# Two-layer perceiver: cross-attention, causal self-attention, routed feed-forward layers

A Trainium2 kernel in raw Bass, and a series of changes to it. Each change is traced through the code, then its result is given.

Each engine runs its own instruction stream, and explicit semaphores with running counts order the streams across two layers. In `cross`, the Tensor engine scores head pairs twice: once for the row maxima that the Vector engine takes, and once with the negated maxima folded into `q_exp` so that the Scalar engine can apply `Exp`. Keys are split into three bf16 parts that pass through a DRAM scratch tensor and come back through the ring `kpair`. In `self_attention`, the scores are computed, their maxima negated into `s_neg`, and the scores recomputed with the key on the partition axis, masked, shifted and exponentiated into `s_sb`, which `values` multiplies with `v32`. All eight PSUM banks are reused from stage to stage, so semaphore counts must also keep two engines off the same bank.

## The inputs

The reference program's inputs, by name, type and shape:

~~~text
x: float32 [2, 128, 128]
ctx_1024: float32 [2, 2048, 128]
mask_Bx1xSxS2_ff0: float32 [2, 1, 128, 2048]
L0_xattn_wq: float32 [128, 16, 8]
L0_xattn_wk: float32 [128, 16, 8]
L0_xattn_wv: float32 [128, 16, 8]
L0_xattn_wo: float32 [16, 8, 128]
L0_attn_W_dq: float32 [64, 128]
L0_attn_W_uq: float32 [128, 64]
L0_attn_W_dkv: float32 [64, 128]
L0_attn_W_uk: float32 [128, 64]
L0_attn_W_uv: float32 [128, 64]
L0_attn_W_o: float32 [128, 128]
L0_ffn_W: float32 [8, 128, 128]
L0_ffn_b: float32 [8, 128]
L0_ffn_logits: float32 [8]
L0_ffn_u: float32 [8]
L1_xattn_Wq: float32 [128, 128]
L1_xattn_Wk: float32 [128, 128]
L1_xattn_Wv: float32 [128, 128]
L1_xattn_Wo: float32 [128, 128]
L1_xattn_bo: float32 [128]
L1_attn_attn_w: float32 [384, 128]
L1_attn_attn_b: float32 [384]
L1_attn_out_w: float32 [128, 128]
L1_attn_out_b: float32 [128]
L1_ffn_router_weight: float32 [16, 128]
L1_ffn_e_bias: float32 [16]
L1_ffn_gate_w: float32 [16, 64, 128]
L1_ffn_up_w: float32 [16, 64, 128]
L1_ffn_down_w: float32 [16, 128, 64]
L1_ffn_sh_gate_w: float32 [128, 128]
L1_ffn_sh_up_w: float32 [128, 128]
L1_ffn_sh_down_w: float32 [128, 128]
~~~

## The kernel

This version passes the check below. Parts that the changes do not touch are left out, as marked.

~~~python
from contextlib import ExitStack
import numpy as np
import concourse.bass as bass
from concourse import mybir
F32 = mybir.dt.float32
BF16 = mybir.dt.bfloat16
U16 = mybir.dt.uint16
U32 = mybir.dt.uint32
I32 = mybir.dt.int32
ALU = mybir.AluOpType
ACT = mybir.ActivationFunctionType
AX = mybir.AxisListType
P = 128
B = 2
H = 16
HD = P // H
SK = 2048
NP = H // 2
NN = NP * B
KB = SK // P
PARTS = 3
SLOTS = [(0, 0), (0, 1), (0, 2), (1, 0), (1, 1), (2, 0)]
K_TIMES = [sum(kp == part for kp, _ in SLOTS) for part in range(PARTS)]
K_LOADS = 2 * PARTS
K_BASE = [sum(K_TIMES[:part]) * HD for part in range(PARTS)]
HR = len(SLOTS) * HD
HOFF = 64
VW = HD + 1
VP = 32
Q_BANK = (0, 1, 4, 5)
WARM = 36
RAMP_BANK = (4, 5, 7, 4)
U = 4
E = 16
FB = E * 64 // P
FB1 = FB + 1
GROUPS = 4
SCALE = float(HD) ** -0.5
BIG = 3.0e38
BIGHALF = 2.0e38
EPS = 1e-5
ROUTED_SCALE = 2.5
PK_A = dict(x=0, wk0=256, ident=384, wq0=512, wv0=640, wo0=768)
PK_A1_W = 512
PK_A_W = 896
PK_B = dict(wk1=0, wv1=128, wq1=256, wo1=384, w_oT=512, w_uv=640, w_uk=704, aq=768, ak=896, av=1024,
            aoT=1152, router=1280, hsel=1296, qsel=1300, sel_o=1304, bq=1322, bk=1323,
            fill=1324, nfill=1325, upper=1326)
PK_B_W = 1454
PK_C = dict(w_dq=0, w_uqT=128, w_dkv=256)
PK_C_W = 384
PK_R = dict(u=0, logits=8, bo1=16, bv=144, bout=272, ebias=400, ones=416)
PK_R_W = 544
PK_M = dict(gate=0, up=1152, down=2304)
PK_M_W = 3456
K1_BANK = (0, 1, 2, 3)
S_BANK = ((4, 5, 6, 7), (0, 1, 2, 3))
PV_BANK = (4, 0)
BACK_BANK = (5, 1)
SUF_BANK = 6
def perceiver_kernel(nc, packA, packB, packC, packR, packM, ffnW, ffnb, mask, ctxT, selq_d, rep_d, cm_d, out):
    with ExitStack() as ctx:
        def sb(name, shape, dt=F32):
            return ctx.enter_context(nc.sbuf_tensor(name, shape, dt))
        sems = {}
        def S(name):
            if name not in sems:
                sems[name] = ctx.enter_context(nc.semaphore(name))
            return sems[name]
        bank = ctx.enter_context(nc.psum_tensor("bank", [P, 8, 512], F32))
        kscr = nc.dram_tensor("k_scratch", (2, B, PARTS, H, HD, SK), BF16, kind="Internal").ap()
        wA = sb("wA", [P, PK_A_W])
        wB = sb("wB", [P, PK_B_W])
        wC = sb("wC", [64, PK_C_W])
        wR = sb("wR", [1, PK_R_W])
        wM = sb("wM", [P, PK_M_W])
        ctxT_s = sb("ctxT_s", [P, B * SK])
        mask_s = sb("mask_s", [P, B, SK])
        selq = sb("selq", [P, 2 * PARTS * P], BF16)
        rep = sb("rep", [PARTS * E, FB * P], BF16)
        ident_b = sb("ident_b", [P, P], BF16)
        cm = sb("cm", [P, 2, 4, P], BF16)
        kparts = sb("kparts", [P, PARTS, B * SK], BF16)
        k_rest = [sb(f"k_rest{i}", [P, 512]) for i in range(4)]
        v_all = [sb(f"v_all{l}", [P, B, KB, H, VW]) for l in range(2)]
        kpair = [sb(f"kpair{i}", [P, SK], BF16) for i in range(U)]
        q_rows = sb("q_rows", [P, NP, B * P], BF16)
        q_rest = sb("q_rest", [P, B * P])
        q_parts = sb("q_parts", [P, PARTS, B * P], BF16)
        q_exp = [sb(f"q_exp{i}", [P, P], BF16) for i in range(2)]
        mx = [sb(f"mx{i}", [P, 4, 2]) for i in range(2)]
# ... lines 92 to 161 left out
        def A_(k, w=P):
            return wA[:, PK_A[k]:PK_A[k] + w]
        def B_(k, w=P):
            return wB[:, PK_B[k]:PK_B[k] + w]
        def C_(k):
            return wC[:, PK_C[k]:PK_C[k] + P]
        def R_(k, w=P):
            return wR[0:1, PK_R[k]:PK_R[k] + w]
# ... lines 170 to 172 left out
        WK = [A_("wk0"), B_("wk1")]
        WV = [A_("wv0"), B_("wv1")]
        WQ = [A_("wq0"), B_("wq1")]
        WO = [A_("wo0"), B_("wo1")]
        def heads_ps(b):
            return bank[:, 7 - b, 256:256 + H * 9].rearrange("p (h c) -> p h c", c=9)
        def s_max_of(b):
            v = s_neg[:, b, :].rearrange("p (j r) -> p j r", j=4)[:, :, 0:P]
            return v.rearrange("p j (g r) -> p g j r", r=32)[:, :, :, 0]
        def r_bank(k):
            return 2 if k % 2 else 7
        def k_bank(l, c):
            return K1_BANK[c] if l else 4 + c
        def v_bank(l, c):
            return 7 - c % 2 if l else 2 + c % 2
# ... lines 188 to 196 left out
        def _(sp):
            sp.dma_start(wA[:, 0:PK_A1_W], packA[:, 0:PK_A1_W]).then_inc(S("in_A"), 16)
            sp.dma_start(ctxT_s[:, 0:1024], ctxT[:, 0:1024]).then_inc(S("in_ctx0"), 16)
            sp.dma_start(wA[:, PK_A1_W:PK_A_W], packA[:, PK_A1_W:PK_A_W]).then_inc(S("in_A2"), 16)
            sp.dma_start(ctxT_s[:, 1024:2048], ctxT[:, 1024:2048]).then_inc(S("in_ctx1"), 16)
            sp.dma_start(selq[:, :].bitcast(U16), selq_d).then_inc(S("in_selq"), 16)
            for c in range(2, 4):
                sp.dma_start(ctxT_s[:, c * 1024:(c + 1) * 1024], ctxT[:, c * 1024:(c + 1) * 1024]) \
                    .then_inc(S(f"in_ctx{c}"), 16)
            for b in range(B):
                sp.dma_start(mask_s[:, b, :], mask[b, 0, :, :]).then_inc(S(f"in_mask{b}"), 16)
            def store_k(l, b, half):
                sp.wait_ge(S("k_low"), 8 * l + 4 * b + 2 * half + 2)
                t = half * SK // 2
                for kp in range(PARTS):
                    sp.dma_start(kscr[l, b, kp, :, :, t:t + SK // 2],
                                 kparts[:, kp, b * SK + t:b * SK + t + SK // 2]).then_inc(S(f"k_stored{b}"), 16)
            def load_k(l, p, b, u):
                for a in range(2):
                    load_head(sp, l, p, b, u, a)
            def cross_k(l, n):
                if n % NP == 0:
                    sp.wait_ge(S(f"k_stored{n // NP}"), 16 * 2 * PARTS * (l + 1))
                if l or n >= U:
                    sp.wait_ge(S("b_done"), 8 * (NN * l + n - U + 1))
                load_k(l, n % NP, n // NP, n % U)
            for half in range(2):
                store_k(0, 0, half)
            sp.wait_ge(S("k_stored0"), 16 * 2 * PARTS)
            sp.wait_ge(S("k_ones"), U)
            load_head(sp, 0, 0, 0, 0, 0)
            for n in range(1, 3):
                cross_k(0, n)
            sp.dma_start(wB[:, :], packB).then_inc(S("in_B"), 16)
            for n in range(3, 6):
                cross_k(0, n)
            for half in range(2):
                store_k(0, 1, half)
                cross_k(0, 6 + half)
            sp.dma_start(biases[:, :, :].rearrange("p k d -> p (k d)"),
                         packR[0:1, PK_R["bo1"]:PK_R["bo1"] + 3 * P].to_broadcast([P, 3 * P])).then_inc(S("in_bias"), 16)
            sp.dma_start(wC[:, :], packC).then_inc(S("in_C"), 16)
            for n in range(8, NN):
                cross_k(0, n)
            sp.dma_start(wM[:, :], packM).then_inc(S("in_M"), 16)
            sp.dma_start(rep[:, :].bitcast(U16), rep_d).then_inc(S("in_M"), 16)
            sp.dma_start(cm[:, :, :, :].rearrange("p t c k -> p (t c k)").bitcast(U16), cm_d).then_inc(S("in_M"), 16)
            sp.wait_ge(S("idx"), 1)
            idx = sp.value_load(gidx[0:1, 0:1], min_val=0, max_val=7)
            sp.dma_start(wsel[:, :], ffnW[bass.ds(idx, 1), :, :]).then_inc(S("in_sel"), 16)
            sp.dma_start(bsel[:, :], ffnb[bass.ds(idx, 1), :].to_broadcast([P, P])).then_inc(S("in_sel"), 16)
            for half in range(2):
                store_k(1, 0, half)
            for n in range(6):
                cross_k(1, n)
            for half in range(2):
                store_k(1, 1, half)
                cross_k(1, 6 + half)
            for n in range(8, NN):
                cross_k(1, n)
            sp.wait_ge(S("y_ready"), 2)
            sp.dma_start(out.rearrange("b t d -> t b d"), x).then_inc(S("out_done"), 16)
            sp.wait_ge(S("out_done"), 16)
        @block.gpsimd
        def _(pool):
            pool.memset(mhalf[:, :], -0.5).then_inc(S("mhalf"), 1)
            two_ones = float(np.array([0x3F80, 0x3F80], np.uint16).view(np.float32)[0])
            for i in range(U):
                pool.memset(kpair[i][:, :].bitcast(F32), two_ones).then_inc(S("k_ones"), 1)
            def norm(ph):
                pool.wait_ge(S(f"{ph}_var"), 1)
                pool.tensor_tensor(y0[:, :], ve[:, :], mhalf[:, :], ALU.pow).then_inc(S(f"{ph}_y0"), 1)
# ... lines 269 to 273 left out
            def split_k(l, i):
# ... lines 275 to 278 left out
                if l and i == 0:
                    pool.wait_ge(S("k_stored1"), 16 * 2 * PARTS)
                pool.tensor_copy(kparts[:, 0, cols], s_sb[:, i, :]).then_inc(S("k_pool"), 1)
                pool.wait_ge(S("k_pool"), done + 1)
                pool.tensor_tensor(k_rest[i][:, :], s_sb[:, i, :], kparts[:, 0, cols], ALU.subtract) \
# ... lines 284 to 289 left out
            def cross(l):
                g0 = NN * l
                for n in range(NN):
                    g = g0 + n
                    m3 = m_rows[n % 2][:, :].rearrange("q (a r) -> q a r", a=2)
                    pool.wait_ge(S("neg_done"), g + 1)
                    if g >= 2:
                        pool.wait_ge(S("qe_rows"), g - 1)
                    pool.tensor_copy(m3[:, :, HR], negm[n % 2][:, :]).then_inc(S("m_high"), 1)
                    pool.wait_ge(S("m_high"), g + 1)
                    pool.tensor_tensor(m3[:, :, HR + 1], negm[n % 2][:, :], m3[:, :, HR], ALU.subtract) \
                        .then_inc(S("m_rows"), 1)
                    if n < 4:
                        split_k(l, n)
            def self_attention(l):
                if l:
                    pool.wait_ge(S("v32"), 2)
                    pool.wait_ge(S("in_bias"), 16)
                    v = v32[:, :, :, 0:HD]
                    bias = biases[:, 1, :].rearrange("p (h d) -> p h d", h=H).unsqueeze(1)
                    pool.tensor_tensor(v, v, bias.to_broadcast([P, B, H, HD]), ALU.add).then_inc(S("v_biased"), 1)
                pool.wait_ge(S("q_s"), l + 1)
                for b in range(B):
                    pool.tensor_tensor(qexp[:, b, :, :], q_s[:, b, :].unsqueeze(1).to_broadcast([P, 4, P]),
                                       B_("hsel", 4).unsqueeze(2).to_broadcast([P, 4, P]), ALU.mult) \
                        .then_inc(S("qexp"), 1)
            pool.wait_ge(S("mhalf"), 1)
            norm("n0")
            pool.wait_ge(S("in_A"), 16)
            pool.tensor_copy(ident_b[:, :], ident).then_inc(S("idents"), 1)
            for c in range(4):
                prep_k(0, c)
            pool.wait_ge(S("m_zero"), 2)
            cross(0)
            for c in range(4):
                prep_k(1, c)
# ... lines 326 to 343 left out
        def _(act):
            act.dma_start(wR[:, :], packR).then_inc(S("in_R"), 16)
            chain = [0]
            def link(ins):
                chain[0] += 1
                ins.then_inc(S("act_link"), 1)
                act.wait_ge(S("act_link"), chain[0])
            def copy(dst, src, scale=1.0):
                return act.activation(dst, src, ACT.Copy, scale=scale)
# ... lines 353 to 357 left out
            def stage_k(l, i):
                act.wait_ge(S("k_ramp"), 4 * l + i + 1)
                copy(s_sb[:, i, :], bank[:, RAMP_BANK[i], :]).then_inc(S("k_staged"), 1)
            def prep_v(l, c):
                act.wait_ge(S("v_proj"), 4 * l + c + 1)
                copy(v_all[l][:, 0, c * 4:c * 4 + 4, :, 0:HD],
                     bank[:, v_bank(l, c), :].rearrange("p (k h d) -> p k h d", k=4, h=H)).then_inc(S("v_copied"), 1)
            def side_v(l, i):
                act.wait_ge(S("v_side"), 8 * l + i + 1)
                copy(v_all[l][:, 1, 2 * i:2 * i + 2, :, 0:HD],
                     bank[:, 6, 256:512].rearrange("p (k h d) -> p k h d", k=2, h=H)).then_inc(S("v_sided"), 1)
            def norm(ph):
                act.wait_ge(S(f"{ph}_xnTp"), 1)
                copy(xnT[:, :], bank[:, 0, 0:256]).then_inc(S(f"{ph}_xnT"), 1)
            def query(l):
                act.wait_ge(S("q_proj"), l + 1)
                copy(q_parts[:, 0, :], bank[:, 1, 0:256], SCALE).then_inc(S("q_high"), 1)
            def cross(l):
                g0 = NN * l
                def put_rows(k):
                    act.wait_ge(S("q_placed"), l + 1)
                    copy(q_rows[:, 2 * k:2 * k + 2, :], bank[:, Q_BANK[k], :].rearrange("p (i q) -> p i q", i=2)) \
                        .then_inc(S("q_rows"), 1)
                def put_qe(n):
                    act.wait_ge(S("qe_rows"), g0 + n + 1)
                    copy(q_exp[n % 2][:, :], bank[:, 6, 0:P]).then_inc(S("qe_put"), 1)
                def take_o(n):
                    act.wait_ge(S("pv_done"), 4 * (g0 + n + 1))
                    copy(o_sb[n % 2][:, :], bank[:, 7, 0:P]).then_inc(S("o_taken"), 1)
                def exp_unit(n, j):
                    act.wait_ge(S("b_done"), 8 * (g0 + n) + j + 1)
                    if j % 2 == 0 and 4 * (g0 + n) + j // 2 >= 2:
                        act.wait_ge(S("pv_done"), 4 * (g0 + n) + j // 2 - 1)
                    act.activation(probs[:, j % 4, :], bank[:, 4 + j % 2, :], ACT.Exp).then_inc(S("exp_done"), 1)
                k1_after = {(14, 7): 0, (15, 2): 1, (15, 4): 2, (15, 6): 3}
                for k in range(2):
                    put_rows(k)
                if l == 0:
                    act.wait_ge(S("gum_sum"), 1)
                    act.activation(gum[:, 33:34], gum[:, 32:33], ACT.Ln).then_inc(S("gum_lse"), 1)
                    act.wait_ge(S("gum_lse"), 1)
                    act.activation(gum[:, 62:63], gum[:, 33:34], ACT.Exp, scale=-1.0)
                for i in range(4):
                    stage_k(l, i)
                put_qe(0)
                for n in range(NN):
                    for j in range(8):
                        exp_unit(n, j)
                        if j == 1 and n:
                            take_o(n - 1)
                        if j == 3 and n < NP:
                            side_v(l, n)
                        if j == 5 and n + 1 < NN:
                            put_qe(n + 1)
                        if l == 0 and (n, j) in k1_after:
                            prep_k(1, k1_after[n, j])
                take_o(NN - 1)
                act.wait_ge(S("oT_p"), l + 1)
                copy(oT[:, :], bank[:, 0, 0:256]).then_inc(S("oT"), 1)
            def self_attention(l):
# ... lines 418 to 431 left out
                def exp_fill(b):
                    act.wait_ge(S("s_neg"), 2 * l + b + 1)
                    act.activation(e_fill[:, b, :].rearrange("p (g j) -> p g j", g=4),
                                   s_max_of(b), ACT.Exp,
                                   bias=B_("fill", 1)).then_inc(S("e_fill"), 1)
                def exp_group(b, g):
                    act.wait_ge(S("st_done"), 8 * l + 4 * b + g + 1)
                    act.activation(s_sb[:, 4 * b + g, :], bank[:, S_BANK[b][g], :], ACT.Exp).then_inc(S("s_exp"), 1)
                def flat(b):
                    act.wait_ge(S("pv_self"), 8 * l + 4 * b + 4)
                    copy(o_flat[:, b, :], bank[:, PV_BANK[b], :]).then_inc(S("o_flat"), 1)
                act.wait_ge(S("neg_t"), 2 * l + 1)
                copy(s_row[:, 0, :, :].rearrange("p j q -> p (j q)"), bank[:, S_BANK[0][3], :]).then_inc(S("s_row"), 1)
                if l:
                    exp_fill(0)
# ... lines 447 to 492 left out
            def tanh(f):
                act.wait_ge(S("f_done"), f + 1)
                act.activation(f_t[:, f, :], bank[:, 3 + f % 4, 0:256], ACT.Tanh, scale=0.5) \
                    .then_inc(S("f_tanh"), 1)
# ... lines 497 to 507 left out
        def _(dve):
            chain = [0]
            def link(ins):
                chain[0] += 1
                ins.then_inc(S("dve_link"), 1)
                dve.wait_ge(S("dve_link"), chain[0])
            V = nc.vector
# ... lines 515 to 533 left out
            def norm(ph, before=None, after=None):
                for b in range(B):
                    last = V.bn_stats(st[:, b, :], x[:, b, :])
                link(last)
                for b in range(B):
                    last = V.bn_aggr(mv[:, b, :], st[:, b, :])
                link(last)
                V.tensor_scalar(ve[:, :], mv[:, :, 1], EPS, None, ALU.add).then_inc(S(f"{ph}_var"), 1)
                if before:
                    before()
                dve.wait_ge(S(f"{ph}_y0"), 1)
                link(V.scalar_tensor_tensor(yt[:, :], y0[:, :], -0.5, y0[:, :], ALU.mult, ALU.mult))
                link(V.tensor_tensor(yt[:, :], ve[:, :], yt[:, :], ALU.mult))
                link(V.scalar_tensor_tensor(rstd[:, :], yt[:, :], 1.5, y0[:, :], ALU.add, ALU.mult))
                for b in range(B):
                    V.tensor_scalar(xn[:, b, :], x[:, b, :], mv[:, b, 0:1], rstd[:, b:b + 1],
                                    ALU.subtract, ALU.mult).then_inc(S(f"{ph}_xn"), 1)
                if after:
                    after()
# ... lines 553 to 565 left out
                V.tensor_tensor(q_parts[:, 2, :], q_rest[:, :], q_parts[:, 1, :], ALU.subtract) \
                    .then_inc(S("q_split"), 1)
            def choose():
                dve.wait_ge(S("gum_lse"), 1)
                link(V.tensor_scalar(gum[:, 36:44], gum[:, 16:24], gum[:, 33:34], None, ALU.subtract))
                dve.wait_ge(S("gum_ln"), 1)
                link(V.tensor_tensor(gum[:, 44:52], gum[:, 36:44], gum[:, 8:16], ALU.subtract))
                link(V.max(gum[:, 52:60], gum[:, 44:52]))
                V.max_index(gidx[:, :], gum[:, 52:60], gum[:, 44:52]).then_inc(S("idx"), 1)
            def cross(l):
                g0 = NN * l
                def put_rows(k):
                    dve.wait_ge(S("q_placed"), l + 1)
                    V.tensor_copy(q_rows[:, 2 * k:2 * k + 2, :],
                                  bank[:, Q_BANK[k], :].rearrange("p (i q) -> p i q", i=2)).then_inc(S("q_rows2"), 1)
                def maxima(n, w):
                    dve.wait_ge(S("a_done"), 4 * (g0 + n) + w + 1)
                    V.tensor_reduce(mx[n % 2][:, w, :], bank[:, 2 * (w % 2):2 * (w % 2) + 2, :], AX.X, ALU.max) \
                        .then_inc(S("max_done"), 1)
                def negate(n):
                    dve.wait_ge(S("max_done"), 4 * (g0 + n + 1))
                    if g0 + n >= 2:
                        dve.wait_ge(S("m_rows"), g0 + n - 1)
                    V.tensor_reduce(negm[n % 2][:, :], mx[n % 2][:, :, :].rearrange("p w a -> p a w"), AX.X, ALU.max,
                                    negate=True).then_inc(S("neg_done"), 1)
                def divide():
                    dve.wait_ge(S("o_heads"), g0 + NN)
                    for b in range(B):
                        V.reciprocal(o_rec[:, b, :], heads_ps(b)[:, :, HD]).then_inc(S("o_rec"), 1)
                    for b in range(B):
                        dve.wait_ge(S("o_rec"), B * l + b + 1)
                        V.tensor_tensor(onorm[:, b, :].rearrange("p (h d) -> p h d", h=H), heads_ps(b)[:, :, 0:HD],
                                        o_rec[:, b, :].unsqueeze(2).to_broadcast([P, H, HD]), ALU.mult) \
                            .then_inc(S("o_div"), 1)
                for k in range(2, 4):
                    put_rows(k)
                for w in range(4):
                    maxima(0, w)
                for w in range(2):
                    maxima(1, w)
                    if w == 0:
                        negate(0)
                for n in range(NN):
                    if n + 1 < NN:
                        maxima(n + 1, 2)
                        maxima(n + 1, 3)
                    elif l == 0:
                        prep_k(1, 1)
                        prep_k(1, 2)
                    if n + 1 < NN:
                        negate(n + 1)
                    if l == 0 and n == 2:
                        choose()
                    if n + 2 < NN:
                        maxima(n + 2, 0)
                        maxima(n + 2, 1)
                    elif l == 0:
                        prep_k(1, 0 if n + 1 < NN else 3)
                divide()
                if l == 0:
                    fold(1)
                for b in range(B):
                    dve.wait_ge(S("o_out"), 2 * l + b + 1)
                    last = V.tensor_tensor(x[:, b, :], bank[:, 1 + b, 0:P], x[:, b, :], ALU.add)
                link(last)
            def self_attention(l, within=None):
                heads4 = B_("hsel", 4).unsqueeze(2).to_broadcast([P, 4, P])
                def expand_k(b):
                    dve.wait_ge(S("k_s"), l + 1)
# ... lines 635 to 670 left out
                dve.wait_ge(S("neg_t"), 2 * l + 2)
                V.tensor_copy(s_row[:, 1, :, :].rearrange("p j q -> p (j q)"), bank[:, S_BANK[1][3], :]).then_inc(S("s_row"), 1)
                if within:
                    within()
# ... lines 675 to 687 left out
            def gum_sum():
                dve.wait_ge(S("gum_exp"), 1)
                V.tensor_reduce(gum[:, 32:33], gum[:, 24:32], AX.X, ALU.add).then_inc(S("gum_sum"), 1)
# ... lines 691 to 693 left out
                prep_k(0, c)
            query(0)
            dve.wait_ge(S("in_mask0"), 16)
            V.tensor_scalar(s_sb[:, 4:8, :].rearrange("p w n -> p (w n)"), mask_s[:, 0, :], 0.0, None, ALU.not_equal,
                            ALU.add, accum_out=flag_f[:, 0:1])
            dve.wait_ge(S("mask1_sum"), 1)
            V.tensor_scalar(flag_f[:, 2:3], flag_f[:, 1:2], 0.0, None, ALU.not_equal).then_inc(S("flag_rows"), 1)
            dve.wait_ge(S("flag_sum"), 1)
            V.tensor_copy(flag_i[:, :], bank[0:1, 7, 0:1]).then_inc(S("flag"), 1)
            cross(0)
            def add_bias(bias, ready):
                ready()
                link(V.tensor_tensor(x[:, :, :], x[:, :, :], bias.unsqueeze(1).to_broadcast([P, B, P]), ALU.add))
            def n1_before():
                fold(2)
            def n1_after():
                fold(3)
            norm("n1", n1_before, n1_after)
            self_attention(0)
# ... lines 713 to 728 left out
            link(V.tensor_tensor(r_scb[:, :, :], r_sc[:, :, :],
                                 bank[:, 1, 64:64 + E].unsqueeze(1).to_broadcast([P, B, E]), ALU.add))
            g4 = r_scb[:, :, :].rearrange("p b (g k) -> p (b g) k", k=4)
            V.tensor_tensor(r_six[:, :, 0:3], g4[:, :, 0:3], g4[:, :, 1:4], ALU.add)
# ... lines 733 to 783 left out
        def _(pe):
            T = nc.tensor
            def mm(out_, lhsT, rhs, start=True, stop=True, **kw):
                return T.matmul(out_, lhsT=lhsT, rhs=rhs, start=start, stop=stop, **kw)
            def prep_k(l, c):
                if l == 0:
                    pe.wait_ge(S(f"in_ctx{c // 2}"), 16)
                mm(bank[:, k_bank(l, c), :], WK[l], ctxT_s[:, c * 512:(c + 1) * 512]).then_inc(S("k_proj"), 1)
            def ramp_k(l, i):
                if l == 0:
                    pe.wait_ge(S(f"in_ctx{2 + i // 2}"), 16)
                if i == 3:
                    pe.wait_ge(S("k_staged"), 4 * l + 1)
                mm(bank[:, RAMP_BANK[i], :], WK[l], ctxT_s[:, (4 + i) * 512:(5 + i) * 512]).then_inc(S("k_ramp"), 1)
            def v_tile(out_, l, t):
                return mm(out_, ctxT_s[:, t * P:(t + 1) * P], WV[l])
            def prep_v(l, c):
                if c >= 2:
                    pe.wait_ge(S("v_copied"), 4 * l + c - 1)
                for i in range(4):
                    last = v_tile(bank[:, v_bank(l, c), i * P:(i + 1) * P], l, 4 * c + i)
                last.then_inc(S("v_proj"), 1)
            def side_v(l, i):
                for t in range(2):
                    last = v_tile(bank[:, 6, 256 + t * P:256 + (t + 1) * P], l, KB + 2 * i + t)
                last.then_inc(S("v_side"), 1)
# ... lines 810 to 814 left out
            def norm(ph):
                transpose_xn(ph)
                pe.wait_ge(S(f"{ph}_xnT"), 1)
            def query(l):
                mm(bank[:, 1, 0:256], WQ[l], xnT[:, :]).then_inc(S("q_proj"), 1)
            def place_q():
                for i in range(2):
                    for s in range(PARTS):
                        for g in range(4):
                            r = slice(32 * g, 32 * g + 32)
                            o = (i * PARTS + s) * P
                            last = mm(bank[:, Q_BANK[g], i * 256:(i + 1) * 256], selq[r, o:o + P],
                                      q_parts[r, s, :], start=(s == 0), stop=(s == PARTS - 1))
                last.then_inc(S("q_placed"), 1)
            def cross(l, masked):
                g0 = NN * l
                def put_exp(n):
                    pe.wait_ge(S("m_rows"), g0 + n + 1)
                    if g0 + n:
                        pe.wait_ge(S("qe_put"), g0 + n)
                    mm(bank[:, 6, 0:P], m_rows[n % 2][:, :], ident_b[:, :], stop=False)
                    mm(bank[:, 6, 0:P], ident_b[:, :], q_rows[:, n % NP, (n // NP) * P:(n // NP + 1) * P], start=False) \
                        .then_inc(S("qe_rows"), 1)
# ... lines 838 to 842 left out
                def a_head(n, w, a):
                    rows, keys = slice(a * HOFF, (a + 1) * HOFF), slice(w * 512, (w + 1) * 512)
                    o = bank[:, 2 * (w % 2) + a, :]
                    last = mm(o, q_rows[rows, n % NP, (n // NP) * P:(n // NP + 1) * P], kpair[n % U][rows, keys],
                              stop=not masked)
                    if masked:
                        last = mm(o, ident, mask_s[:, n // NP, keys], start=False)
                    return last
                def b_unit(n, j):
                    k, a = j // 2, j % 2
                    rows = slice(a * HOFF, (a + 1) * HOFF)
                    if j == 0:
                        pe.wait_ge(S("qe_put"), g0 + n + 1)
                    if n == 0 and j == 0:
                        pe.wait_ge(S("k_staged"), 4 * (l + 1))
                    if 8 * (g0 + n) + j >= 2:
                        pe.wait_ge(S("exp_done"), 8 * (g0 + n) + j - 1)
                    for t in range(4):
                        c = 4 * k + t
                        o = bank[:, 4 + j % 2, t * P:(t + 1) * P]
                        last = mm(o, kpair[n % U][rows, c * P:(c + 1) * P], q_exp[n % 2][rows, :], stop=not masked)
                        if masked:
                            last = mm(o, mask_s[:, n // NP, c * P:(c + 1) * P], ident, start=False)
                    last.then_inc(S("b_done"), 1)
                def pv_group(n, k):
                    if k == 0 and g0 + n:
                        pe.wait_ge(S("o_taken"), g0 + n)
                    pe.wait_ge(S("exp_done"), 8 * (g0 + n) + 2 * k + 2)
                    if n == NP and k == 0:
                        pe.wait_ge(S("v_sided"), 8 * (l + 1))
                    for t in range(4):
                        for a in range(2):
                            row = (2 * a + t % 2) * 32
                            last = mm(bank[row:row + VW, 7, 0:P], v_all[l][:, n // NP, 4 * k + t, n % NP * 2 + a, :],
                                      probs[:, 2 * (k % 2) + a, t * P:(t + 1) * P],
                                      start=(k == 0 and t < 2), stop=(k == KB // 4 - 1 and t >= 2))
                    last.then_inc(S("pv_done"), 1)
                def heads(n):
                    pe.wait_ge(S("o_taken"), g0 + n + 1)
                    mm(heads_ps(n // NP)[:, n % NP * 2:n % NP * 2 + 2, :], o_sb[n % 2][:, :], sel_o) \
                        .then_inc(S("o_heads"), 1)
                k1_at = {(14, 3): 0, (15, 0): 1, (15, 1): 2, (15, 2): 3}
                pe.wait_ge(S("q_rows"), 2 * (l + 1))
                pe.wait_ge(S("q_rows2"), 2 * (l + 1))
                for i, (n, w) in enumerate([(0, 0), (0, 1), (0, 2), (0, 3), (1, 0), (1, 1)]):
                    a_ready(n, w)
                    a_head(n, w, 0)
                    a_head(n, w, 1).then_inc(S("a_done"), 1)
                    if 1 <= i < 5:
                        ramp_k(l, i - 1)
                put_exp(0)
                if l == 0:
                    pe.wait_ge(S("in_B"), 16)
                for n in range(NN):
                    for k in range(4):
                        an, aw = (n + 1, 2 + k) if k < 2 else (n + 2, k - 2)
                        if k == 3 and n < NP:
                            pe.wait_ge(S("v_sided"), 8 * l + n + 1)
                        if k == 3 and n + 1 < NN:
                            put_exp(n + 1)
                        b_unit(n, 2 * k)
                        if an < NN:
                            a_ready(an, aw)
                            a_head(an, aw, 1)
                            a_head(an, aw, 0).then_inc(S("a_done"), 1)
                        b_unit(n, 2 * k + 1)
                        if k == 0 and n < NP:
                            side_v(l, n)
                        if k == 1 and n:
                            heads(n - 1)
                        if l == 0 and (n, k) in k1_at:
                            if n + 1 < NN:
                                pe.wait_ge(S("max_done"), 4 * NN)
                            prep_k(1, k1_at[n, k])
                        if k:
                            pv_group(n, k - 1)
                        elif n:
# ... lines 920 to 922 left out
            def cross_out(l):
# ... lines 924 to 930 left out
                if l == 0:
                    pe.wait_ge(S("in_B"), 16)
                    pe.wait_ge(S("in_C"), 16)
                    mm(bank[:, 4, 0:P], C_("w_dq"), C_("w_uqT"))
# ... lines 935 to 944 left out
            def self_attention(l):
# ... lines 946 to 951 left out
                    pe.wait_ge(S("k_rest1"), 4 + 4)
                for b in range(B):
                    last = mm(bank[:, 3, b * P:(b + 1) * P], xnT[:, b * P:(b + 1) * P], wv)
                last.then_inc(S("v_self"), 1)
                if l == 0:
                    pe.wait_ge(S("v_copied"), 6)
                    pe.wait_ge(S("in_M"), 48)
                def group(g):
                    return slice(32 * g, 32 * g + 32)
                def mask(b, t, groups):
                    for c in range(4):
                        for g in groups:
                            mm(bank[group(c), S_BANK[b][g], :].rearrange("p (j k) -> p j k", j=4),
                               ident_b[group(g), group(g)], cm[group(g), t, c, :].unsqueeze(1).to_broadcast([32, 4, P]),
                               stop=False)
                def scores(b):
                    if b:
                        pe.wait_ge(S("q_s"), l + 1)
                        pe.wait_ge(S("v32"), l + 1)
                    mask(b, 0, range(4))
                    pe.wait_ge(S("q_s"), l + 1)
                    pe.wait_ge(S("kexp"), 2 * l + b + 1)
                    for g in range(4):
                        last = mm(bank[:, S_BANK[b][g], :], q_s[group(g), b, :],
                                  kexp[group(g), b, :, :].rearrange("p j k -> p (j k)"), start=False)
                    last.then_inc(S("sa_done"), 1)
                def neg_rows(b):
                    pe.wait_ge(S("s_neg"), 2 * l + b + 1)
                    for j in range(4):
                        last = T.transpose(bank[:, S_BANK[b][3], j * P:(j + 1) * P],
                                           s_neg[:, b, j * P:(j + 1) * P], ident)
                    last.then_inc(S("neg_t"), 1)
                def turned(b):
                    pe.wait_ge(S("k_s"), l + 1)
                    pe.wait_ge(S("qexp"), 2 * l + b + 1)
                    mask(b, 1, range(3))
                    for g in range(4):
                        if g == 3:
                            pe.wait_ge(S("s_row"), 2 * l + b + 1)
                            mask(b, 1, range(3, 4))
                        mm(bank[:, S_BANK[b][g], :], k_s[group(g), b, :],
                           qexp[group(g), b, :, :].rearrange("p j q -> p (j q)"), start=False, stop=False)
                def subtract(b):
                    for g in range(4):
                        mm(bank[:, S_BANK[b][g], :], ones_sq[group(g), :],
                           s_row[group(g), b, :, :].rearrange("p j q -> p (j q)"), start=False)                             .then_inc(S("st_done"), 1)
                def values(b, g):
                    if g == 0 and b == 0:
                        pe.wait_ge(S("v_biased"), 1) if l else pe.wait_ge(S("v32"), 1)
                    pe.wait_ge(S("s_exp"), 8 * l + 4 * b + g + 1)
                    for t in range(4):
                        last = mm(bank[t * 32:(t + 1) * 32, PV_BANK[b], g * P:(g + 1) * P], v32[:, b, 4 * g + t, :],
                                  s_sb[:, 4 * b + g, t * P:(t + 1) * P])
                    last.then_inc(S("pv_self"), 1)
                def back(b):
                    pe.wait_ge(S("o_flat"), 2 * l + b + 1)
                    for g in range(4):
                        last = T.transpose(bank[:, BACK_BANK[b], g * P:(g + 1) * P], o_flat[:, b, g * P:(g + 1) * P], ident)
                    last.then_inc(S("o_back"), 1)
# ... lines 1011 to 1055 left out
            mm(bank[0:1, 7, 0:1], flag_f[:, 0:1], ones_col, stop=False)
            mm(bank[0:1, 7, 0:1], flag_f[:, 2:3], ones_col, start=False).then_inc(S("flag_sum"), 1)
            pe.wait_ge(S("flag"), 1)
            pe.wait_ge(S("m_zero"), 2)
# ... lines 1060 to 1093 left out
            mm(bank[:, 1, 64:64 + E], ones_row, R_("ebias", E)).then_inc(S("r_logits"), 1)
            pe.wait_ge(S("in_M"), 48)
            def inner(f):
                if f >= 4:
# ... lines 1098 to 1130 left out
            for f in range(3, FB):
                down(f, False, False)
            last = down(FB, False, True)
            last.then_inc(S("down_done"), 1)
def constants():
    one = np.uint16(0x3F80)
    selq = np.zeros((P, 2, PARTS, P), np.uint16)
    for h in range(H):
        for kp, qp in SLOTS:
            for d in range(HD):
                selq[h * HD + d, h // 2 % 2, qp, (h % 2) * HOFF + K_BASE[kp] + d * K_TIMES[kp] + qp] = one
    sel_o = np.zeros((P, 2, 9), np.float32)
    for t in range(4):
        for c in range(VW):
            sel_o[t * 32 + c, t // 2, c] = 1.0
    hsel = np.zeros((P, 4), np.float32)
    qsel = np.zeros((P, 4), np.float32)
    for h in range(H):
        hsel[h * HD:(h + 1) * HD, h % 4] = 1.0
        qsel[h * HD:(h + 1) * HD, h // 4] = SCALE
    rep = np.zeros((PARTS, E, FB * P), np.uint16)
    for e in range(E):
        rep[:, e, e * 64:(e + 1) * 64] = one
    rep = rep.reshape(PARTS * E, FB * P)
    fill = np.full((P, 1), -10000.0, np.float32)
    fill[P - 1] = -BIG
    later = np.arange(P)[:, None] < np.arange(P)[None, :]
    low = np.uint16(np.float32(-BIG).view(np.uint32) >> 16)
    cm = np.stack([np.where(m, low, np.uint16(0)).reshape(4, 32, P).transpose(1, 0, 2) for m in (later, later.T)], axis=1)
    cm = np.tile(cm.reshape(32, 8 * P), (4, 1)).astype(np.uint16)
    return cm, fill, later.T.astype(np.float32), selq.reshape(P, 2 * PARTS * P), sel_o.reshape(P, 18), hsel, qsel, rep
def kernel(**inp):
    import concourse.bacc as bacc
    from concourse.bass_utils import run_bass_kernel_spmd
    f = {k: np.ascontiguousarray(v) for k, v in inp.items()}
    cm, fill, upper, selq, sel_o, hsel, qsel, rep = constants()
    x = f["x"]
    ident = np.eye(P, dtype=np.float32)
    packA = np.concatenate([x[0], x[1], f["L0_xattn_wk"].reshape(P, P), ident, f["L0_xattn_wq"].reshape(P, P),
                            f["L0_xattn_wv"].reshape(P, P), f["L0_xattn_wo"].reshape(P, P)], axis=1)
    aw = f["L1_attn_attn_w"].reshape(H, 3, HD, P)
    ab = f["L1_attn_attn_b"].reshape(H, 3, HD)
    aq, ak, av = (aw[:, i].reshape(P, P).T for i in range(3))
    bq, bk, bv = (ab[:, i].reshape(P) for i in range(3))
    packB = np.concatenate([f["L1_xattn_Wk"].T, f["L1_xattn_Wv"].T, f["L1_xattn_Wq"].T, f["L1_xattn_Wo"].T,
                            f["L0_attn_W_o"].T, f["L0_attn_W_uv"], f["L0_attn_W_uk"], aq, ak, av,
                            f["L1_attn_out_w"].T, f["L1_ffn_router_weight"].T, hsel, qsel, sel_o,
                            bq[:, None], bk[:, None], fill, -fill, upper], axis=1)
    packC = np.concatenate([f["L0_attn_W_dq"], f["L0_attn_W_uq"].T, f["L0_attn_W_dkv"]], axis=1)
    packR = np.concatenate([f["L0_ffn_u"], f["L0_ffn_logits"], f["L1_xattn_bo"], bv, f["L1_attn_out_b"],
                            f["L1_ffn_e_bias"], np.ones(P, np.float32)])[None, :]
    down = np.concatenate([f["L1_ffn_down_w"].transpose(0, 2, 1).reshape(E * 64, P), f["L1_ffn_sh_down_w"].T], axis=0)
    packM = np.concatenate([f["L1_ffn_gate_w"].reshape(E * 64, P).T, f["L1_ffn_sh_gate_w"].T,
                            f["L1_ffn_up_w"].reshape(E * 64, P).T, f["L1_ffn_sh_up_w"].T,
                            down.reshape(FB1, P, P).transpose(1, 0, 2).reshape(P, FB1 * P)], axis=1)
    ctxT = f["ctx_1024"].reshape(B * SK, P).T
    ins = dict(packA=packA, packB=packB, packC=packC, packR=packR, packM=packM, ffnW=f["L0_ffn_W"], ffnb=f["L0_ffn_b"],
               mask=f["mask_Bx1xSxS2_ff0"], ctxT=ctxT, selq_d=selq, rep_d=rep, cm_d=cm)
    nc = bacc.Bacc("TRN2", target_bir_lowering=False, num_devices=1)
    arrays, args = {}, []
    for name, a in ins.items():
        a = np.ascontiguousarray(a)
        arrays["in_" + name] = a
        args.append(nc.dram_tensor("in_" + name, a.shape, mybir.dt.from_np(a.dtype), kind="ExternalInput").ap())
    out = nc.dram_tensor("out_0", (B, P, P), F32, kind="ExternalOutput").ap()
    perceiver_kernel(nc, *args, out)
    r = run_bass_kernel_spmd(nc, [arrays], core_ids=[0])
    return r.results[0]["out_0"]
~~~

## The check

Each version is built for the chip and then run in the instruction-level simulator with its race detector on. The run must end, and the outputs must be finite and agree with the reference within bounds. A version can fail by a data race (a PSUM bank conflict among them), a semaphore race, a deadlock, NaN or inf, wrong values, a read of memory that it has not written, or a refusal by the build. The simulator fills memory that was never written with NaN and refuses most reads of bytes that still belong to an earlier tile.

## Change 1, to the kernel above

~~~diff
--- before.py
+++ after.py
@@ -313,6 +313,11 @@
                     pool.tensor_tensor(qexp[:, b, :, :], q_s[:, b, :].unsqueeze(1).to_broadcast([P, 4, P]),
                                        B_("hsel", 4).unsqueeze(2).to_broadcast([P, 4, P]), ALU.mult) \
                         .then_inc(S("qexp"), 1)
+                for w in range(8):
+                    pool.wait_ge(S("s_exp"), 8 * l + w + 1)
+                    v = s_sb[:, w, :].rearrange("p (j q) -> p j q", j=4)
+                    pool.affine_select(out=v, in_=v, compare_op=ALU.is_ge, fill=0.0, base=0, pattern=[[0, 4], [1, P]],
+                                       channel_multiplier=-1).then_inc(S("s_cut"), 1)
             pool.wait_ge(S("mhalf"), 1)
             norm("n0")
             pool.wait_ge(S("in_A"), 16)
~~~

After the exponentials of each self-attention layer, the Pool engine now runs an `affine_select` in place on each of the eight slices of `s_sb`, incrementing `s_cut` after each. Two things are to be checked: whether the select keeps every entry of `s_sb` that the causal mask in `cm` allows, and whether each read of `s_sb` in `values` is ordered against the Pool write of the same slice.

In `turned` the stationary operand is `k_s[group(g), b, :]`, so in `s_sb` the partition is the key and the last free index is the query. The mask there takes `t` = 1 of `cm`, built from `later.T`, which is hugely negative where the query index is below the key index. The select evaluates `q - p` from `channel_multiplier=-1` and `pattern=[[0, 4], [1, P]]` and keeps entries where it is at least 0. Those are exactly the allowed pairs, so the first place holds.

Slice 4b + g is written by `exp_group`, which raises `s_exp` to 8l + 4b + g + 1. Pool waits for that count, rewrites the slice and raises `s_cut`. The matmuls of `values` wait for `S("s_exp"), 8 * l + 4 * b + g + 1`, the same count. In layer 0, with b = 0 and g = 0, `s_exp` = 1 releases both engines at once. The Pool count awaited in `turned`, `qexp`, comes from instructions ahead of the select, and `values` has no wait on `s_cut`. The Tensor engine reads slice 0 while Pool may still be writing it.

Verdict: it fails with a data race.

Result: the version failed with a data race.

~~~text
RaceCondition: Single-core race (core 0)
READ(s_sb) without proper synchronization with prior op WRITE(s_sb) which is Pool instruction #75, but this READ is only synchronized with Pool instructions through #74.
Prior Instruction I-498 :  PL TensorScalarAffineSelect wait:S[s_exp]>=1 out=[dt.float32@s_sb_set:[[4096, 128], [1, 512]]] in=[R[Pool_zero], dt.float32@s_sb_set:[[4096, 128], [1, 512]]] base=0 pattern=[[0, 4], [1, 128]] channel_multiplier=-1 compare_op=AluOpType.is_ge fill_value=nan  update:S[s_cut]++1
Current Instruction I-6505 :  PE Matmult wait:S[s_exp]>=1 out=[dt.float32@bank_set+2048:[[4096, 32], [1, 128]]] in=[dt.float32@s_sb_set:[[4096, 128], [1, 128]], dt.float32@v_all0_set+1024:[[4608, 128], [1, 32]]] start_tensor_calc=True stop_tensor_calc=True tile_size=(128, 32) tile_position=(0, 0) 
~~~

## Change 2, to the kernel above

~~~diff
--- before.py
+++ after.py
@@ -572,12 +572,12 @@
                 link(V.tensor_tensor(gum[:, 44:52], gum[:, 36:44], gum[:, 8:16], ALU.subtract))
                 link(V.max(gum[:, 52:60], gum[:, 44:52]))
                 V.max_index(gidx[:, :], gum[:, 52:60], gum[:, 44:52]).then_inc(S("idx"), 1)
+            def put_rows(l, k):
+                dve.wait_ge(S("q_placed"), l + 1)
+                V.tensor_copy(q_rows[:, 2 * k:2 * k + 2, :],
+                              bank[:, Q_BANK[k], :].rearrange("p (i q) -> p i q", i=2)).then_inc(S("q_rows2"), 1)
             def cross(l):
                 g0 = NN * l
-                def put_rows(k):
-                    dve.wait_ge(S("q_placed"), l + 1)
-                    V.tensor_copy(q_rows[:, 2 * k:2 * k + 2, :],
-                                  bank[:, Q_BANK[k], :].rearrange("p (i q) -> p i q", i=2)).then_inc(S("q_rows2"), 1)
                 def maxima(n, w):
                     dve.wait_ge(S("a_done"), 4 * (g0 + n) + w + 1)
                     V.tensor_reduce(mx[n % 2][:, w, :], bank[:, 2 * (w % 2):2 * (w % 2) + 2, :], AX.X, ALU.max) \
@@ -597,14 +597,14 @@
                         V.tensor_tensor(onorm[:, b, :].rearrange("p (h d) -> p h d", h=H), heads_ps(b)[:, :, 0:HD],
                                         o_rec[:, b, :].unsqueeze(2).to_broadcast([P, H, HD]), ALU.mult) \
                             .then_inc(S("o_div"), 1)
-                for k in range(2, 4):
-                    put_rows(k)
+                if l:
+                    for k in range(2, 4):
+                        put_rows(l, k)
                 for w in range(4):
                     maxima(0, w)
+                negate(0)
                 for w in range(2):
                     maxima(1, w)
-                    if w == 0:
-                        negate(0)
                 for n in range(NN):
                     if n + 1 < NN:
                         maxima(n + 1, 2)
@@ -700,6 +700,8 @@
             V.tensor_scalar(flag_f[:, 2:3], flag_f[:, 1:2], 0.0, None, ALU.not_equal).then_inc(S("flag_rows"), 1)
             dve.wait_ge(S("flag_sum"), 1)
             V.tensor_copy(flag_i[:, :], bank[0:1, 7, 0:1]).then_inc(S("flag"), 1)
+            for k in range(2, 4):
+                put_rows(0, k)
             cross(0)
             def add_bias(bias, ready):
                 ready()
~~~

`put_rows` moves out of the Vector engine's `cross`, with its layer 0 calls placed just before `cross(0)`, and `negate(0)` now runs before both `maxima(1, w)` calls. Two things are to be checked: whether `q_rows` and `q_rows2` still get the same writes and counts in both layers, and whether the waits of `negate(0)` on `max_done` and `m_rows` can be met without the later `maxima`.

For layer 0, `put_rows(0, k)` runs for k = 2 and 3 directly ahead of `cross(0)`, after the copy that raises `flag`. Inside `cross`, `if l:` runs the same two calls for layer 1. Each call still waits for `q_placed` >= l + 1, writes `q_rows[:, 2 * k:2 * k + 2, :]` from `Q_BANK[k]` and adds 1 to `q_rows2`. The count is 2 after layer 0 and 4 after layer 1, which are the values of the Tensor engine's wait `2 * (l + 1)`. No write is lost or doubled.

`negate(0)` waits for `max_done` >= 4(g0 + 1). In layer 0 that is 4, supplied by `maxima(0, 0)` to `maxima(0, 3)`, which stand ahead of it. In layer 1 it is 68: layer 0's 16 units give 64, and the same four calls give the rest. The `m_rows` wait is skipped in layer 0 and asks for 15 in layer 1, where Pool's first `cross` has given 16. `negate(0)` reads `mx[0]`, while `maxima(1, w)` writes `mx[1]`, so the new order takes no input away. `neg_done` still rises once per unit, in unit order.

Verdict: it passes the check.

Result: the version passed the check.

## Change 3, to the kernel above

~~~diff
--- before.py
+++ after.py
@@ -889,15 +889,11 @@
                     a_head(n, w, 0)
                     a_head(n, w, 1).then_inc(S("a_done"), 1)
                     if 1 <= i < 5:
-                        ramp_k(l, i - 1)
+                        prep_v(l, 3 + i)
                 put_exp(0)
-                if l == 0:
-                    pe.wait_ge(S("in_B"), 16)
                 for n in range(NN):
                     for k in range(4):
                         an, aw = (n + 1, 2 + k) if k < 2 else (n + 2, k - 2)
-                        if k == 3 and n < NP:
-                            pe.wait_ge(S("v_sided"), 8 * l + n + 1)
                         if k == 3 and n + 1 < NN:
                             put_exp(n + 1)
                         b_unit(n, 2 * k)
@@ -906,8 +902,6 @@
                             a_head(an, aw, 1)
                             a_head(an, aw, 0).then_inc(S("a_done"), 1)
                         b_unit(n, 2 * k + 1)
-                        if k == 0 and n < NP:
-                            side_v(l, n)
                         if k == 1 and n:
                             heads(n - 1)
                         if l == 0 and (n, k) in k1_at:
~~~

On the Tensor engine, `cross` now calls `prep_v` for chunks 4 to 7 in place of `ramp_k`, and drops the `side_v` calls, the wait on `in_B` ahead of its loop and the wait on `v_sided` in the loop. Two things are to be checked: whether every remaining wait on `k_ramp`, `k_staged`, `v_side`, `v_sided` and `v_copied` is still met, and whether the banks `v_bank` names are free when `prep_v` writes them.

`ramp_k` raises `k_ramp`, four times per layer, from the calls that the diff removes. The Scalar engine's `stage_k(0, 0)` waits for `k_ramp` >= 1, and `b_unit(0, 0)` waits for `k_staged` >= 4. Those waits, and the Scalar engine's waits on `v_side`, lose their source. That is a deadlock in the making, but it parks the Scalar engine there and the Tensor engine further on, at or before `b_unit(0, 0)`.

An earlier step breaks first. `v_bank(0, 4)` is `2 + c % 2` = 2. At i = 1 the Tensor engine issues `a_head(0, 1, 0)` and `a_head(0, 1, 1)` into banks 2 and 3, raising `a_done` to 2. It then calls `prep_v(0, 4)`, which waits only for `v_copied` >= 3, supplied by chunks 0 to 2, and writes four tiles into bank 2. On the Vector engine, `maxima(0, 1)` is released by `a_done` >= 2 and reads banks 2 and 3. `prep_v` has no wait on `max_done`, so a write and a read share bank 2 unordered. The Trainium skill's page "PSUM — Partial Sum Buffer" calls this a collision, and the scores can be overwritten as well.

Verdict: it fails with a data race.

Result: the version failed with a data race.

~~~text
PsumBankConflict: PSUM bank conflict (core 0): DVE READ(bank) and the earlier PE WRITE(bank) both use PSUM bank 2, partitions 0-31, and nothing orders them: the earlier instruction is PE instruction #93 and engine DVE is only synchronized with PE instructions through #89. Two engines may not access one 2048-byte PSUM bank within the same 32-partition quadrant at the same time, reads included and whether or not their bytes overlap (here partitions 0-127 on PE and 0-127 on DVE): the bank is one single-ported RAM per partition and the hardware does not arbitrate. On trn2 the NEFF runs to completion and NRT reports TRAINIUM_NC_ERROR_TYPE_PSUM_COLLISION (NRT_EXEC_COMPLETED_WITH_ERR, code 1004), a colliding read can return corrupted data and a colliding Activation or DVE write is mostly dropped; measured for every pairing of a PE write, an Activation read or write and a DVE read or write in one block, clean across quadrants and across banks. Order the two with a semaphore wait, or put them on different banks. (neuron-cc's scheduler fences such pairs, in a pass concourse does not run; Tile serializes the accesses to each PSUM bank.)
[cut]
~~~
